# A change to a kernel

A Trainium2 kernel in raw Bass. Each change is traced through the code before it is run; then its result is given, and at the end why.

## The inputs

From the reference program:

~~~python
kernel_name = 'mk_seq_preln_d2_jaxref_r8_7530a3'
~~~

The reference program's inputs, by name, type and shape:

~~~text
L0_attn_h: float32 [4, 1024, 128]
L0_attn_Wqvk: float32 [128, 384]
L0_attn_Wo: float32 [128, 128]
L0_ffn_router_w: float32 [128, 8]
L0_ffn_gate_proj: float32 [8, 128, 352]
L0_ffn_up_proj: float32 [8, 128, 352]
L0_ffn_down_proj: float32 [8, 352, 128]
L1_attn_w_q: float32 [128, 128]
L1_attn_w_k: float32 [128, 32]
L1_attn_w_v: float32 [128, 32]
L1_attn_w_o: float32 [128, 128]
L1_attn_g: float32 [128]
L1_ffn_W1: float32 [128, 512]
L1_ffn_b1: float32 [512]
L1_ffn_quantum_phases: float32 [512]
L1_ffn_quantum_weights_real: float32 [512]
L1_ffn_quantum_weights_imag: float32 [512]
L1_ffn_W2: float32 [512, 128]
L1_ffn_b2: float32 [128]
~~~

## The kernel

This version passes the check below. Parts that the changes do not touch are left out, as marked.

~~~python
from contextlib import ExitStack
import numpy as np
import concourse.bass as bass
from concourse import mybir
F32 = mybir.dt.float32
BF16 = mybir.dt.bfloat16
ALU = mybir.AluOpType
ACT = mybir.ActivationFunctionType
AX = mybir.AxisListType.X
P = 128
B, S, D = 4, 1024, 128
H, HD, KV = 16, 8, 4
T = B * S // P
GT = 4
NG = T // GT
GW = GT * P
# ... lines 17 to 19 left out
FC = F1 // P
LN_EPS = 1e-5
RMS_EPS = float(np.finfo(np.float32).eps)
# ... lines 23 to 25 left out
SPL = 3
CROSS = SPL * SPL * HD
KROWS = CROSS + SPL
SLOTS = 4
PR = 8
HALF = 512
TWO_PI = 2.0 * np.pi
# ... lines 33 to 36 left out
AT_ONE = 1
class Chain:
    def __init__(self, eng, sem, own_wait=False):
        self.eng, self.sem, self.start, self.n, self.own_wait = eng, sem, 0, 0, own_wait
    def done(self, ins):
        self.n += 1
        ins.then_inc(self.sem, 1)
        self.eng.wait_ge(self.sem, self.start + self.n)
        if self.own_wait:
            self.eng.nop(nofuse=True)
    def loop(self, turn, each):
        self.first = self.start + self.n
        self.start, self.n = self.first + turn * each, 0
    def end_loop(self, turns, each):
        assert self.n == each, (self.n, each)
        self.start, self.n = self.first + turns * each, 0
# ... lines 53 to 94 left out
def build(nc, h_in, Wqvk, Wo0, router_w, gate_proj, up_proj, down_proj, w_q, w_k, w_v, w_o, g_rms,
          W1, b1, phases, w_real, w_imag, W2, b2, rope, out):
    q_parts = [nc.dram_tensor(f"q_parts{l}", (SPL, P, B * S), BF16, kind="Internal").ap() for l in range(2)]
    k_parts = [nc.dram_tensor(f"k_parts{l}", (SPL, r, B * S), BF16, kind="Internal").ap()
               for l, r in enumerate((P, KV * HD))]
    x_dram = h_in.rearrange("b (t p) d -> p (b t) d", p=P)
    out_dram = out.rearrange("b (t p) d -> p (b t) d", p=P)
    with ExitStack() as ctx:
        def sb(name, shape, dt=F32):
            return ctx.enter_context(nc.sbuf_tensor(name, shape, dt))
        def sem(name):
            return ctx.enter_context(nc.semaphore(name))
        x = sb("x", [P, T, D])
        attn = sb("attn", [P, T, D])
        v1 = sb("v1", [P, T, H * (HD + 1)])
        Q = sb("Q", [P, SLOTS, 4, S], BF16)
        K = sb("K", [P, SLOTS, 4, S], BF16)
        V = sb("V", [P, SLOTS, 8, 4 * (HD + 1)])
        probs = sb("probs", [P, PR, HALF])
# ... lines 114 to 119 left out
        spare = Q[:, :, :, :].rearrange("p s j n -> p (s j n)").bitcast(F32)
# ... lines 121 to 130 left out
        wqvk = sb("wqvk", [P, 3 * D])
        wo0 = sb("wo0", [P, D])
        wr = sb("wr", [P, E])
        wg = sb("wg", [P, E, F0])
        wu = sb("wu", [P, E, F0])
        wd = sb("wd", [P, len(FCH), E, D])
        wq1 = sb("wq1", [P, D])
        wk1 = sb("wk1", [P, KV * HD])
        wv1 = sb("wv1", [P, KV * HD])
        wo1 = sb("wo1", [P, D])
        gcol = sb("gcol", [P, 1])
        w1 = sb("w1", [P, F1])
        w2 = sb("w2", [P, FC, D])
        b1c = sb("b1c", [P, FC])
        th = sb("th", [P, FC])
        wrl = sb("wrl", [P, FC])
# ... lines 147 to 157 stand in the diff
        hT = sb("hT", [P, GW])
# ... lines 159 to 166 stand in the diff
        rb = sb("rb", [P, GT, E])
        rc = sb("rc", [P, GT, E])
        r1 = sb("r1", [P, GT])
        r2 = sb("r2", [P, GT])
        cmp1 = sb("cmp1", [P, GT, E, E])
        cmp2 = sb("cmp2", [P, GT, E, E])
        tc1 = sb("tc1", [P, FC])
        tc2 = sb("tc2", [P, FC])
        thr = sb("thr", [P, FC])
        thc = sb("thc", [P, FC])
        sin_th = sb("sin_th", [P, FC])
        cos_th = sb("cos_th", [P, FC])
        coef = sb("coef", [P, FC])
        argb = sb("argb", [P, FC])
        y = sb("y", [P, GT, D])
        ps = ctx.enter_context(nc.psum_tensor("ps", [P, 8, 512], F32))
# ... lines 183 to 196 stand in the diff
        pre = {n: sem("pre_" + n) for n in
               ("attn_staged", "a_turned", "a_ready", "wo_out", "stats", "rstd", "normed", "turned", "h_ready",
                "logits", "shifted", "exped", "weights")}
        moe = {n: sem("moe_" + n) for n in ("gate", "up", "silu", "mul", "down", "acc")}
        ff = {n: sem("ff_" + n) for n in
              ("attn_staged", "a_turned", "a_ready", "wo_out", "added", "stats", "rstd", "normed", "turned", "h_ready",
# ... lines 203 to 209 stand in the diff
            (w1[:, :], W1), (w2[:, :, :], W2.rearrange("(c p) d -> p c d", p=P)), (b1c[:, :], b1),
            (th[:, :], phases), (wrl[:, :], w_real), (wim[:, :], w_imag),
            (b2r[:, :], b2.rearrange("(a d) -> a d", a=1).broadcast_to([P, D])), (ropeT[:, :], rope),
        ]
        starting = [s[l][n] for l in range(2) for n in from_one] + [moe["down"]] + \
            [ff[n] for n in ("arg", "y_ready", "a_turned", "stored")]
        block = ctx.enter_context(nc.Block())
        def apart(eng):
# ... lines 218 to 237 stand in the diff
                        heads = heads[:, 4 * q:4 * q + 4, :] if l == 0 else heads[:, q:H:KV, :]
                        for r in range(SPL):
                            row = (a * SPL + r) * HD
                            sp.dma_start(Q[row:row + HD, q, :, :], heads).then_inc(loaded[l][q], 16)
                            keys = k_parts[l][r, :, bass.ts(b, S)].rearrange("(h i) n -> i h n", i=HD)
                            keys = keys[:, 4 * q:4 * q + 4, :] if l == 0 else keys[:, q:q + 1, :]
                            sp.dma_start(K[row:row + HD, q, 0:keys.shape[1], :], keys).then_inc(loaded[l][q], 16)
                    w = (HD + 1) * (4 if l == 0 else 1)
                    sp.dma_start(V[:, q, :, 0:w], v1[:, bass.ts(b, 8), w * q:w * q + w]).then_inc(loaded[l][q], 16)
                def negmax_rows(q, g):
                    sp.wait_ge(sl["negmaxT_ready"], g + 1)
# ... lines 249 to 255 stand in the diff
                negmax_rows(0, 0)
                def batch(b, final):
                    for q in range(4):
                        g = 4 * b + q
                        if q == 0 or not final:
                            sp.wait_ge(sl["o_turned"], 2 * g + AT_ONE)
                            load(b if q == 0 else b + 1, (q + 3) % 4)
                        if q < 3 or not final:
                            negmax_rows((q + 1) % 4, g + 1)
                with sp.Fori(0, B - 1) as b:
                    batch(b, False)
                batch(B - 1, True)
            with sp.Fori(0, NG) as u:
                sp.wait_ge(ff["y_ready"], u + 1 + AT_ONE)
                sp.dma_start(out_dram[:, bass.ts(u, GT), :], y[:, :, :]).then_inc(ff["stored"], 16)
            sp.wait_ge(ff["stored"], 16 * NG + AT_ONE)
        @block.gpsimd
        def _(pool):
            own = Chain(pool, pool_own, own_wait=True)
            own.done(pool.memset(ident[:, :], 0.0))
            own.done(pool.memset(identb[:, :], 0.0))
# ... lines 277 to 282 stand in the diff
            pool.affine_select(out=causal[:, :], in_=causal[:, :], compare_op=ALU.is_ge, fill=MASKED, base=0,
                               pattern=[[-1, P]], channel_multiplier=1).then_inc(consts, 1)
            pool.affine_select(out=lower[:, :, :], in_=lower[:, :, :], compare_op=ALU.is_ge, fill=1.0, base=0,
# ... lines 286 to 317 stand in the diff
                own.done(pool.tensor_scalar(turns[:, c, :], arg[:, c, :], 1.0, ROUND, ALU.mult, ALU.add))
                pool.tensor_scalar(turns[:, c, :], turns[:, c, :], -ROUND, 1.0,
                                   ALU.add, ALU.mult).then_inc(ff["turns"], 1)
            def add_b2(u):
                pool.wait_ge(ff["stored"], 16 * u + AT_ONE)
                pool.tensor_tensor(y[:, :, :], x[:, bass.ts(u, GT), :],
                                   b2r[:, :].unsqueeze(1).broadcast_to([P, GT, D]), ALU.add)\
                    .then_inc(ff["added"], 1)
            def feed_forward(u, before=True, now=True, following=True, more=True):
                for c in range(FC):
                    if now:
                        turn_counts(u, c)
                    if c == 2 and more:
# ... lines 331 to 336 left out
            with pool.Fori(0, NG - 3) as v:
                own.loop(v, 1 + FC)
                feed_forward(v + 1)
            own.end_loop(NG - 3, 1 + FC)
            feed_forward(NG - 2, more=False)
            feed_forward(NG - 1, following=False, more=False)
            feed_forward(NG, now=False, following=False, more=False)
        @block.tensor
        def _(pe):
            def turn(src, bank, done):
                for k in range(GT):
                    last = pe.transpose(ps[:, bank, k * P:(k + 1) * P], src[:, k, :], ident[:, :])
# ... lines 349 to 372 stand in the diff
                rows = HD + 1
                def pass_a(quad, slot, j, i):
                    n = 32 * quad + 8 * j + i
                    buf = score_a(i % 2)
                    kj = j if l == 0 else 0
                    if not isinstance(n, int) or n >= 2:
                        pe.wait_ge(sl["max_done"], n - 1)
                    w = hd.keys(i)
                    for c in range(0, w, 512):
                        e = min(c + 512, w)
                        diag = hd.causal and e == w
                        last = pe.matmul(buf[:, c:e], Q[0:CROSS, slot, j, i * P:(i + 1) * P],
                                         K[0:CROSS, slot, kj, c:e], start=True, stop=not diag)
                        if diag:
                            last = pe.matmul(buf[:, w - P:w], identb[:, :], causal[:, :],
                                             start=False, stop=True)
                    last.then_inc(sl["scores"], 1)
                def pass_b(g, q, m, j):
# ... lines 391 to 396 left out
                    last = pe.matmul(ps[:, 4 + j % 2, c:HALF], K[0:KROWS, q, kj, t * P:(t + 1) * P],
                                     Q[0:KROWS, q, j, h * HALF + c:(h + 1) * HALF], start=True, stop=not diag)
                    if diag:
                        last = pe.matmul(ps[:, 4 + j % 2, c:c + P], causal[:, :], identb[:, :],
                                         start=False, stop=True)
                    last.then_inc(sl["scoresT"], 1)
                def pv(g, q, m):
# ... lines 404 to 407 left out
                    for j in range(4):
# ... lines 409 to 411 left out
                        last = pe.matmul(ps[32 * j:32 * j + rows, PV_BANK, c:HALF],
# ... lines 413 to 422 left out
                def out_turn(g, h, turned_max):
# ... lines 424 to 426 left out
                    for k in range(4):
                        last = pe.transpose(ps[:, MISC, k * P:(k + 1) * P], oT[:, k * P:(k + 1) * P], ident[:, :])
# ... lines 429 to 463 left out
            def prepare(u, stage):
# ... lines 465 to 468 left out
                elif stage == 1:
                    pe.wait_ge(pre["a_ready"], u + 1)
                    pe.wait_ge(pre["weights"], u)
                    for k in range(GT):
                        last = pe.matmul(ps[:, 7, k * D:(k + 1) * D], aT[:, k * P:(k + 1) * P], wo0[:, :],
# ... lines 474 to 478 left out
                else:
                    pe.wait_ge(pre["h_ready"], u + 1)
                    for k in range(GT):
                        last = pe.matmul(ps[:, 7, k * E:(k + 1) * E], hT[:, k * P:(k + 1) * P], wr[:, :],
# ... lines 483 to 495 left out
            def down(u, e):
# ... lines 497 to 499 left out
                for k in range(GT):
                    for c, (f, w) in enumerate(FCH):
                        last = pe.matmul(ps[:, 4 + e % 2, k * D:(k + 1) * D],
# ... lines 503 to 513 left out
            def ff_prepare(u, stage):
# ... lines 515 to 517 left out
                elif stage == 1:
                    pe.wait_ge(ff["a_ready"], u + 1)
                    for k in range(GT):
                        pe.matmul(ps[:, 1, k * D:(k + 1) * D], aT[:, k * P:(k + 1) * P], wo1[:, :],
                                  start=True, stop=False)
                        last = pe.matmul(ps[:, 1, k * D:(k + 1) * D], aT[:, k * P:(k + 1) * P], ident[:, :],
# ... lines 524 to 535 left out
            def ff_out(u, c):
                pe.wait_ge(ff["relu"], FC * u + c + 1)
                if c == 0:
                    pe.wait_ge(ff["y_ready"], u + AT_ONE)
                for k in range(GT):
                    last = pe.matmul(ps[:, 6, k * D:(k + 1) * D], act1[:, c, k * P:(k + 1) * P], w2[:, c, :],
                                     start=(c == 0 and k == 0), stop=(c == FC - 1), skip_group_check=True)
                last.then_inc(ff["y_out"], 1)
            def feed_forward(u, before=True, now=True, following=True, more=True):
# ... lines 545 to 549 left out
                if more:
# ... lines 551 to 554 left out
                    ff_hidden(u, 2)
                if more:
                    ff_prepare(u + 2, 1)
                if now:
                    ff_hidden(u, 3)
                if before:
                    ff_out(u - 1, 2)
# ... lines 562 to 571 stand in the diff
                experts(u, True)
            experts(NG - 1, False)
            project(1)
            attention(1)
            for stage in range(3):
                ff_prepare(0, stage)
            for stage in range(2):
                ff_prepare(1, stage)
            feed_forward(0, before=False)
            with pe.Fori(0, NG - 3) as v:
                feed_forward(v + 1)
            feed_forward(NG - 2, more=False)
            feed_forward(NG - 1, following=False, more=False)
# ... lines 585 to 622 stand in the diff
                def negmax_copy(g):
                    act.wait_ge(sl["negmaxT_psum"], g + 1)
                    if not isinstance(g, int) or g > 0:
                        act.wait_ge(sl["negmax_rows"], 16 * SPL * g)
                    act.activation(negmaxT[:, :], ps[0:SPL * 32, MISC, 0:P // 2].bitcast(BF16),
                                   ACT.Copy).then_inc(sl["negmaxT_ready"], 1)
                negmax_copy(0)
                def batch(b, final):
                    for q in range(4):
                        g = 4 * b + q
                        for ev in hd.events:
                            if ev[0] == "B":
# ... lines 635 to 640 left out
                                act.activation(probs[:, (4 * m + j) % PR, c:HALF], ps[:, 4 + j % 2, c:HALF],
                                               ACT.Exp, scale=SCALE).then_inc(sl["exp_done"], 1)
                            elif ev[0] == "OC":
                                act.wait_ge(sl["pv_done"], G * g + hd.last_of_half[ev[1]] + 3)
                                act.activation(oT[:, :], ps[:, PV_BANK, :], ACT.Copy)\
                                    .then_inc(sl["o_copied"], 1)
# ... lines 647 to 651 left out
            def prepare(u, stage):
                if stage == 0:
                    act.wait_ge(pre["a_turned"], u + 1)
                    act.activation(aT[:, :], ps[:, 6, :], ACT.Copy).then_inc(pre["a_ready"], 1)
                elif stage == 2:
                    act.wait_ge(pre["turned"], u + 1)
                    act.wait_ge(pre["logits"], u)
                    act.activation(hT[:, :], ps[:, 6, :], ACT.Copy)
                    act.activation(hT_all[:, bass.ts(u, GW)], ps[:, 6, :], ACT.Copy).then_inc(pre["h_ready"], 1)
# ... lines 661 to 663 left out
            def experts(u, more):
                for e in range(E):
                    for c, (f, w) in enumerate(FCH):
                        n = 3 * (E * u + e) + c
                        par = (3 * e + c) % 2
                        act.wait_ge(moe["gate"], n + 1)
                        act.wait_ge(moe["mul"], n + 1)
# ... lines 671 to 677 stand in the diff
            with act.Fori(0, NG - 1) as u:
                experts(u, True)
            experts(NG - 1, False)
            project(1)
            attention(1)
            def ff_prepare(u, stage):
                if stage == 0:
                    act.wait_ge(ff["a_turned"], u + 1 + AT_ONE)
                    act.activation(aT[:, :], ps[:, 0, :], ACT.Copy).then_inc(ff["a_ready"], 1)
                else:
                    act.wait_ge(ff["turned"], u + 1)
                    act.activation(hT_all[:, bass.ts(u, GW)], ps[:, 7, :], ACT.Copy).then_inc(ff["h_ready"], 1)
            def hidden(u, c):
# ... lines 691 to 693 left out
                act.activation(arg[:, c, :], ps[:, 2 + c, :], ACT.Identity, bias=argb[:, c:c + 1],
                               scale=0.1 / TWO_PI).then_inc(ff["arg"], 1)
                act.activation(hid[:, c, :], ps[:, 2 + c, :], ACT.Identity, bias=b1c[:, c:c + 1])\
                    .then_inc(ff["hid"], 1)
            def sines(u, c):
                act.wait_ge(ff["reduced"], FC * u + c + 1)
                act.activation(arg[:, c, :], arg[:, c, :], ACT.Sin, scale=2.0 * PI_IN).then_inc(ff["sine"], 1)
# ... lines 701 to 724 left out
            with act.Fori(0, NG - 3) as v:
                feed_forward(v + 1)
            feed_forward(NG - 2, more=False)
            feed_forward(NG - 1, following=False, more=False)
            feed_forward(NG, now=False, following=False, more=False)
        @block.vector
# ... lines 731 to 737 stand in the diff
            def reduce_angle(dst, src):
                own.done(dve.tensor_scalar(tc1[:, :], src, 1.0 / TWO_PI, ROUND, ALU.mult, ALU.add))
                own.done(dve.tensor_scalar(tc1[:, :], tc1[:, :], ROUND, None, ALU.subtract))
# ... lines 741 to 759 stand in the diff
                    last = dve.bn_stats(stats[:, k, :], x[:, u * GT + k, :])
                own.done(last)
                apart(dve)
                for k in range(GT):
                    last = dve.bn_aggr(mv[:, k, :], stats[:, k, :])
                last.then_inc(ready, 1)
            def normalise(u, rstd_ready, dst, done):
                dve.wait_ge(rstd_ready, u + 1)
                for k in range(GT):
                    last = dve.tensor_scalar(dst[:, k, :], x[:, u * GT + k, :], mv[:, k, 0:1], rstd[:, k:k + 1],
                                             ALU.subtract, ALU.mult)
# ... lines 771 to 810 stand in the diff
                    n = 32 * quad + 8 * j + i
                    dve.wait_ge(sl["scores"], n + 1)
                    dve.tensor_reduce(rowmax[:, par, 8 * j + i:8 * j + i + 1], score_a(i % 2)[:, 0:hd.keys(i)],
                                      AX, ALU.max).then_inc(sl["max_done"], 1)
                def negmax_split(g, par):
                    dve.wait_ge(sl["max_done"], 32 * g + 32)
                    if not isinstance(g, int) or g > 0:
                        dve.wait_ge(sl["negmaxT_psum"], g)
                    mx = rowmax[:, par, :]
                    own.done(dve.tensor_scalar(negmax[:, 0, :], mx, -1.0, None, ALU.mult))
                    own.done(dve.scalar_tensor_tensor(negrest[:, :], mx, -1.0, negmax[:, 0, :],
                                                      ALU.mult, ALU.subtract))
                    own.done(dve.tensor_copy(negmax[:, 1, :], negrest[:, :]))
                    dve.tensor_tensor(negmax[:, 2, :], negrest[:, :], negmax[:, 1, :], ALU.subtract)\
                        .then_inc(sl["negmax_ready"], 1)
                def normalise_out(g, b, q, h):
                    dve.wait_ge(sl["o_turned"], 2 * g + h + 1 + AT_ONE)
# ... lines 828 to 832 left out
                    dve.tensor_tensor(dst, o[:, :, :, 0:HD], rden[:, :, :].unsqueeze(3).broadcast_to([P, 4, 4, HD]),
                                      ALU.mult).then_inc(sl["attn_done"], 1)
# ... lines 835 to 854 left out
                per = 4 * (3 + 2)
# ... lines 856 to 860 left out
            def prepare(u, stage):
# ... lines 862 to 870 left out
                elif stage == 3:
# ... lines 872 to 893 left out
                    dve.tensor_tensor(ew[:, bass.ts(u, GT), :], rc[:, :, :], over_e(r2[:, :]), ALU.mult)\
                        .then_inc(pre["weights"], 1)
            def multiply(u, e):
                for c, (f, w) in enumerate(FCH):
                    n = 3 * (E * u + e) + c
                    par = (3 * e + c) % 2
                    if c == 0 and e:
                        dve.wait_ge(moe["down"], E * u + e - 1 + AT_ONE)
                    dve.wait_ge(moe["silu"], n + 3)
                    dve.wait_ge(moe["up"], n + 1)
                    dve.tensor_tensor(acts[0:w, e % 2, c, :], ps[0:w, 2 + par, :], gated[0:w, par, :], ALU.mult)\
                        .then_inc(moe["mul"], 1)
            def accumulate(u, e):
                n = E * u + e
                dve.wait_ge(moe["down"], n + 1 + AT_ONE)
                dve.wait_ge(moe["acc"], n + 2)
                if e == 0:
                    dve.wait_ge(pre["weights"], u + 1)
                for k in range(GT):
                    xs = x[:, u * GT + k, :]
                    last = dve.scalar_tensor_tensor(xs, ps[:, 4 + e % 2, k * D:(k + 1) * D],
                                                    ew[:, u * GT + k, e:e + 1], xs, ALU.mult, ALU.add)
                last.then_inc(moe["acc"], 1)
            def experts(u, more):
                for e in range(E):
                    multiply(u, e)
                    if e:
                        accumulate(u, e - 1)
                    if more and e in (0, 3):
                        prepare(u + 1, e // 2)
# ... lines 924 to 931 stand in the diff
                prepare(0, stage)
            chain = 2 + 11
            with dve.Fori(0, NG - 1) as u:
                own.loop(u, chain)
                experts(u, True)
            own.end_loop(NG - 1, chain)
            experts(NG - 1, False)
            dve.wait_ge(moe["acc"], E * NG + 2)
            project(1)
            attention(1)
            dve.wait_ge(s[1]["attn_done"], 2 * NQ + AT_ONE)
            def ff_prepare(u, stage):
                if stage == 0:
                    dve.wait_ge(ff["a_turned"], u + AT_ONE)
                    dve.tensor_copy(tokens[:, :, :], attn[:, bass.ts(u, GT), :]).then_inc(ff["attn_staged"], 1)
# ... lines 947 to 951 left out
                else:
                    dve.wait_ge(ff["stats"], u + 1)
                    if not isinstance(u, int) or u > 0:
                        dve.wait_ge(ff["turned"], u)
                    normalise(u, ff["rstd"], tokens2, ff["normed"])
            def reduced(u, c):
                dve.wait_ge(ff["turns"], FC * u + c + 1)
                dve.tensor_tensor(arg[:, c, :], arg[:, c, :], turns[:, c, :], ALU.subtract)\
                    .then_inc(ff["reduced"], 1)
# ... lines 961 to 1000 left out
def rope_table():
    i = np.arange(HD)
    theta = np.power(np.float32(10000.0), (-2.0 * (i // 2) / HD).astype(np.float32))
# ... lines 1004 to 1006 left out
    return np.ascontiguousarray(np.tile(factor.T, (H, 1)), dtype=np.float32)
# ... lines 1008 to 1023 left out
~~~

## The check

Each version is built for the chip and then run in the instruction-level simulator with its race detector on. The run must end, and the outputs must be finite and agree with the reference within bounds. A version can fail by a data race, a semaphore race, a deadlock, NaN or inf, wrong values, a read of memory that it has not written, or a refusal by the build. The simulator fills memory that was never written with NaN and refuses most reads of bytes that still belong to an earlier tile. The race detector takes semaphore waits and drains, with what follows from them, as order. Queue order serves between TensorE's matmuls and transposes, except in the row-tile case below; on another engine it does not order a compute instruction's write after an earlier compute instruction's read, whatever the distance. It also counts as data races, when nothing orders them, two engines on one PSUM bank and 32-partition quadrant, reads included; two matmuls from different row tiles of one tiling mode into one bank and quadrant; and two Pool instructions in which different Q7 cores both read or both write the same 16 partitions, the cores being counted from each operand's start partition. A wait on an engine's compute instruction covers its earlier compute instructions. Most reads of SBUF or PSUM bytes last written under another tensor's name are refused, padding included.

## Change 1, to the kernel above

~~~diff
--- before.py
+++ after.py
@@ -147,11 +147,16 @@
         wim = sb("wim", [P, FC])
         b2r = sb("b2r", [P, D])
         ropeT = sb("ropeT", [P, S])
+        stats_all = sb("stats_all", [P, T, 6])
+        mv_all = sb("mv_all", [P, T, 2])
+        rstd_all = sb("rstd_all", [P, T])
+        rtmp_all = sb("rtmp_all", [P, T])
+        rms_all = sb("rms_all", [P, T])
+        power_all = sb("power_all", [P, T])
         stats = sb("stats", [P, GT, 6])
         mv = sb("mv", [P, GT, 2])
         rstd = sb("rstd", [P, GT])
         rtmp = sb("rtmp", [P, GT])
-        rms = sb("rms", [P, GT])
         power = sb("power", [P, GT])
         tokens = sb("tokens", [P, GT, D])
         tokens2 = sb("tokens2", [P, GT, D])
@@ -159,8 +164,8 @@
         aT = sb("aT", [P, GW])
         qk32 = probs[:, 0:2, :]
         rest = probs[:, 2:4, :]
-        parts = probs[:, 4:7, :].rearrange("p a n -> p (a n)").bitcast(BF16)\
-            .rearrange("p (a c n) -> p a c n", a=2, c=SPL)
+        parts = spare[:, B * S:B * S + 2 * SPL * GW].bitcast(BF16)\
+            .rearrange("p (two a c n) -> p two a c n", two=2, a=2, c=SPL)
         ew = sb("ew", [P, T, E])
         lower = sb("lower", [P, E, E])
         ra = sb("ra", [P, GT, E])
@@ -183,14 +188,15 @@
         def score_a(n):
             return ps[:, 2 * n:2 * n + 2, :].rearrange("p b n -> p (b n)")
         PV_BANK, MISC = 6, 7
-        x_in, w_in = sem("x_in"), sem("w_in")
+        x_in = [sem(f"x_in{b}") for b in range(B)]
+        wqvk_in, w_in = sem("wqvk_in"), sem("w_in")
         consts = sem("consts")
         vec, pool_own = sem("vector_own"), sem("gpsimd_own")
         names = ("normed", "turned", "h_ready", "stats_ready", "rstd_ready", "q_out", "k_out", "v_out", "qk_sb",
-                 "v_taken", "split_done", "parts_written", "scores", "max_done", "negmax_ready", "negmaxT_psum",
+                 "v_taken", "hi_done", "rest_done", "mid_done", "split_done", "parts_written", "scores", "max_done", "negmax_ready", "negmaxT_psum",
                  "negmaxT_ready", "negmax_rows", "scoresT", "exp_done", "pv_done", "o_copied", "o_turned",
                  "attn_done")
-        from_one = ("h_ready", "v_out", "qk_sb", "v_taken", "split_done", "parts_written", "o_copied", "o_turned",
+        from_one = ("qk_sb", "v_taken", "rest_done", "split_done", "parts_written", "o_copied", "o_turned",
                     "attn_done")
         s = [{n: sem(f"{n}{l}") for n in names} for l in range(2)]
         loaded = [[sem(f"loaded{l}_{k}") for k in range(SLOTS)] for l in range(2)]
@@ -203,7 +209,7 @@
                "hidden", "arg", "hid", "turns", "reduced", "sine", "mixed", "relu", "y_out", "y_ready", "stored")}
         theta = {n: sem("theta_" + n) for n in ("reduced", "sines", "coef")}
         weights = [
-            (wqvk[:, :], Wqvk), (wo0[:, :], Wo0), (wr[:, :], router_w),
+            (wo0[:, :], Wo0), (wr[:, :], router_w),
             (wg[:, :, :], gate_proj.rearrange("e d f -> d e f")), (wu[:, :, :], up_proj.rearrange("e d f -> d e f")),
             *[(wd[0:w, c, :, :], down_proj[:, f:f + w, :].rearrange("e f d -> f e d")) for c, (f, w) in enumerate(FCH)],
             (wq1[:, :], w_q), (wk1[:, :], w_k), (wv1[:, :], w_v), (wo1[:, :], w_o), (gcol[:, :], g_rms),
@@ -218,20 +224,26 @@
             eng.nop(nofuse=True)
         @block.sync
         def _(sp):
-            sp.dma_start(x[:, :, :], x_dram).then_inc(x_in, 16)
+            for b in range(B):
+                tiles = slice(b * (T // B), (b + 1) * (T // B))
+                sp.dma_start(x[:, tiles, :], x_dram[:, tiles, :]).then_inc(x_in[b], 16)
             for semaphore in starting:
                 sp.sem_inc(semaphore, 1)
+            for l in range(2):
+                sp.sem_inc(s[l]["parts_written"], 32)
             sp.sem_inc(ff["y_out"], FC)
             for l in range(2):
                 sl = s[l]
                 rows_k = P if l == 0 else KV * HD
-                with sp.Fori(0, NG) as u:
-                    sp.wait_ge(sl["split_done"], 2 * u + 2 + AT_ONE)
-                    sp.dma_start(q_parts[l][:, :, bass.ts(u, GW)].rearrange("c p n -> p c n"),
-                                 parts[:, 0, :, :]).then_inc(sl["parts_written"], 16)
-                    sp.dma_start(k_parts[l][:, :, bass.ts(u, GW)].rearrange("c p n -> p c n"),
-                                 parts[0:rows_k, 1, :, :]).then_inc(sl["parts_written"], 16)
-                sp.wait_ge(sl["parts_written"], 32 * NG + AT_ONE)
+                with sp.Fori(0, NG // 2) as v:
+                    for half in range(2):
+                        u = 2 * v + half
+                        sp.wait_ge(sl["split_done"], 2 * u + 2 + AT_ONE)
+                        sp.dma_start(q_parts[l][:, :, bass.ts(u, GW)].rearrange("c p n -> p c n"),
+                                     parts[:, half, 0, :, :]).then_inc(sl["parts_written"], 16)
+                        sp.dma_start(k_parts[l][:, :, bass.ts(u, GW)].rearrange("c p n -> p c n"),
+                                     parts[0:rows_k, half, 1, :, :]).then_inc(sl["parts_written"], 16)
+                sp.wait_ge(sl["parts_written"], 32 * NG + 32 + AT_ONE)
                 def load(b, q):
                     for a in range(SPL):
                         heads = q_parts[l][a, :, bass.ts(b, S)].rearrange("(h i) n -> i h n", i=HD)
@@ -249,7 +261,7 @@
                     for c in range(SPL):
                         sp.dma_start(Q[CROSS + c:CROSS + c + 1, q, :, :].rearrange("c j (i n) -> c (j i) n", n=P),
                                      negmaxT[32 * c:32 * c + 32, :]).then_inc(sl["negmax_rows"], 16)
-                sp.wait_ge(consts, 6)
+                sp.wait_ge(consts, 5)
                 sp.wait_ge(sl["v_taken"], NG + AT_ONE)
                 for q in range(3):
                     load(0, q)
@@ -277,6 +289,7 @@
             own.done(pool.memset(causal[:, :], 0.0))
             own.done(pool.memset(lower[:, :, :], 0.0))
             own.done(pool.memset(power[:, :], -0.5))
+            own.done(pool.memset(power_all[:, :], -0.5))
             for m in (ident, identb):
                 pool.affine_select(out=m[:, :], in_=m[:, :], compare_op=ALU.not_equal, fill=1.0, base=0,
                                    pattern=[[-1, P]], channel_multiplier=1).then_inc(consts, 1)
@@ -286,32 +299,33 @@
                                pattern=[[-1, E], [1, E]], channel_multiplier=0).then_inc(consts, 1)
             own.done(pool.memset(v1[:, :, :], 1.0))
             pool.memset(K[64:96, :, :, :], 1.0).then_inc(consts, 1)
-            def inverse(ready, done, u, with_rms=False):
+            def inverse(ready, done, u):
                 pool.wait_ge(ready, u + 1)
                 apart(pool)
-                if not with_rms:
-                    own.done(pool.tensor_scalar(rtmp[:, :], mv[:, :, 1], LN_EPS, 1.0, ALU.add, ALU.mult))
-                    pool.tensor_tensor(rstd[:, :], rtmp[:, :], power[:, :], ALU.pow).then_inc(done, 1)
+                own.done(pool.tensor_scalar(rtmp[:, :], mv[:, :, 1], LN_EPS, 1.0, ALU.add, ALU.mult))
+                pool.tensor_tensor(rstd[:, :], rtmp[:, :], power[:, :], ALU.pow).then_inc(done, 1)
+            def inverse_all(l):
+                pool.wait_ge(s[l]["stats_ready"], NG)
+                apart(pool)
+                var = mv_all[:, :, 1]
+                own.done(pool.tensor_scalar(rtmp_all[:, :], var, LN_EPS, 1.0, ALU.add, ALU.mult))
+                if l == 0:
+                    pool.tensor_tensor(rstd_all[:, :], rtmp_all[:, :], power_all[:, :], ALU.pow)\
+                        .then_inc(s[l]["rstd_ready"], 1)
                     return
-                own.done(pool.tensor_scalar(rtmp[:, :], mv[:, :, 1], LN_EPS, 1.0, ALU.add, ALU.mult))
-                own.done(pool.tensor_tensor(rms[:, :], rtmp[:, :], power[:, :], ALU.pow))
-                own.done(pool.tensor_tensor(rtmp[:, :], mv[:, :, 1], rms[:, :], ALU.mult))
-                own.done(pool.tensor_tensor(rtmp[:, :], rtmp[:, :], rms[:, :], ALU.mult))
-                own.done(pool.tensor_scalar(rtmp[:, :], rtmp[:, :], RMS_EPS, 1.0, ALU.add, ALU.mult))
-                own.done(pool.tensor_tensor(rtmp[:, :], rtmp[:, :], power[:, :], ALU.pow))
-                pool.tensor_tensor(rstd[:, :], rms[:, :], rtmp[:, :], ALU.mult).then_inc(done, 1)
-            with pool.Fori(0, NG) as u:
-                own.loop(u, 1)
-                inverse(s[0]["stats_ready"], s[0]["rstd_ready"], u)
-            own.end_loop(NG, 1)
+                own.done(pool.tensor_tensor(rms_all[:, :], rtmp_all[:, :], power_all[:, :], ALU.pow))
+                own.done(pool.tensor_tensor(rtmp_all[:, :], var, rms_all[:, :], ALU.mult))
+                own.done(pool.tensor_tensor(rtmp_all[:, :], rtmp_all[:, :], rms_all[:, :], ALU.mult))
+                own.done(pool.tensor_scalar(rtmp_all[:, :], rtmp_all[:, :], RMS_EPS, 1.0, ALU.add, ALU.mult))
+                own.done(pool.tensor_tensor(rtmp_all[:, :], rtmp_all[:, :], power_all[:, :], ALU.pow))
+                pool.tensor_tensor(rstd_all[:, :], rms_all[:, :], rtmp_all[:, :], ALU.mult)\
+                    .then_inc(s[l]["rstd_ready"], 1)
+            inverse_all(0)
             with pool.Fori(0, NG) as u:
                 own.loop(u, 1)
                 inverse(pre["stats"], pre["rstd"], u)
             own.end_loop(NG, 1)
-            with pool.Fori(0, NG) as u:
-                own.loop(u, 6)
-                inverse(s[1]["stats_ready"], s[1]["rstd_ready"], u, True)
-            own.end_loop(NG, 6)
+            inverse_all(1)
             def turn_counts(u, c):
                 pool.wait_ge(ff["arg"], FC * u + c + 1 + AT_ONE)
                 apart(pool)
@@ -349,24 +363,35 @@
                 last.then_inc(done, 1)
             def project(l):
                 sl = s[l]
-                with pe.Fori(0, NG) as u:
+                if l == 0:
+                    wq, wv, wk = (wqvk[:, n * D:(n + 1) * D] for n in range(3))
+                    rk, wd_v = P, D
+                else:
+                    wq, wk, wv, rk, wd_v = wq1[:, :], wk1[:, :], wv1[:, :], KV * HD, KV * HD
+                read = sl["rest_done"] if l == 0 else sl["qk_sb"]
+                def turned(u, half):
                     pe.wait_ge(sl["normed"], u + 1)
-                    pe.wait_ge(sl["h_ready"], u + AT_ONE)
-                    turn(tokens, 0, sl["turned"])
-                    pe.wait_ge(sl["h_ready"], u + 1 + AT_ONE)
-                    pe.wait_ge(sl["qk_sb"], 2 * u + AT_ONE)
-                    pe.wait_ge(sl["v_taken"], u + AT_ONE)
-                    if l == 0:
-                        wq, wv, wk = (wqvk[:, n * D:(n + 1) * D] for n in range(3))
-                        rk, wd_v = P, D
-                    else:
-                        wq, wk, wv, rk, wd_v = wq1[:, :], wk1[:, :], wv1[:, :], KV * HD, KV * HD
-                    pe.matmul(ps[:, 1, :], wq, hT[:, :], start=True, stop=True).then_inc(sl["q_out"], 1)
-                    pe.matmul(ps[0:rk, 2, :], wk, hT[:, :], start=True, stop=True).then_inc(sl["k_out"], 1)
+                    turn(tokens, 4 * half, sl["turned"])
+                def projected(u, half):
+                    h, bank = (hT, aT)[half], 4 * half
+                    pe.wait_ge(sl["h_ready"], u + 1)
+                    if not isinstance(u, int) or u >= 2:
+                        pe.wait_ge(read, 2 * u - 2 + AT_ONE)
+                        pe.wait_ge(sl["v_taken"], u - 1 + AT_ONE)
+                    pe.matmul(ps[:, bank + 1, :], wq, h[:, :], start=True, stop=True).then_inc(sl["q_out"], 1)
+                    pe.matmul(ps[0:rk, bank + 2, :], wk, h[:, :], start=True, stop=True).then_inc(sl["k_out"], 1)
                     for k in range(GT):
-                        last = pe.matmul(ps[:, 3, k * wd_v:(k + 1) * wd_v], hT[:, k * P:(k + 1) * P], wv,
+                        last = pe.matmul(ps[:, bank + 3, k * wd_v:(k + 1) * wd_v], h[:, k * P:(k + 1) * P], wv,
                                          start=True, stop=True)
                     last.then_inc(sl["v_out"], 1)
+                turned(0, 0)
+                turned(1, 1)
+                projected(0, 0)
+                with pe.Fori(0, NG // 2 - 1) as v:
+                    for half in range(2):
+                        turned(2 * v + half + 2, half)
+                        projected(2 * v + half + 1, 1 - half)
+                projected(NG - 1, 1)
             def attention(l):
                 sl, hd = s[l], LAYERS[l]
                 G, nB = hd.G, 4 * hd.G
@@ -562,10 +587,11 @@
                     ff_out(u - 1, 3)
                 if now:
                     ff_out(u, 0)
-            pe.wait_ge(consts, 6)
-            pe.wait_ge(w_in, 16 * len(weights))
+            pe.wait_ge(consts, 5)
+            pe.wait_ge(wqvk_in, 16)
             project(0)
             attention(0)
+            pe.wait_ge(w_in, 16 * len(weights))
             for stage in range(4):
                 prepare(0, stage)
             with pe.Fori(0, NG - 1) as u:
@@ -585,38 +611,56 @@
             feed_forward(NG, now=False, following=False, more=False)
         @block.scalar
         def _(act):
+            act.dma_start(wqvk[:, :], Wqvk).then_inc(wqvk_in, 16)
             for dst, src in weights:
                 act.dma_start(dst, src).then_inc(w_in, 16)
             act.sem_inc(moe["silu"], 2)
             for l in range(2):
                 act.sem_inc(s[l]["exp_done"], 2)
-            act.wait_ge(consts, 6)
-            act.wait_ge(w_in, 16 * len(weights))
-            act.wait_ge(theta["reduced"], 1)
-            act.activation(sin_th[:, :], thr[:, :], ACT.Sin).then_inc(theta["sines"], 1)
-            act.activation(cos_th[:, :], thc[:, :], ACT.Sin).then_inc(theta["sines"], 1)
             def project(l):
                 sl = s[l]
-                with act.Fori(0, NG) as u:
+                nh = H if l == 0 else KV
+                rows = (P, P if l == 0 else KV * HD)
+                def input_of(u, half):
+                    h = (hT, aT)[half]
                     act.wait_ge(sl["turned"], u + 1)
-                    act.wait_ge(sl["v_out"], u + AT_ONE)
+                    if not isinstance(u, int) or u >= 2:
+                        act.wait_ge(sl["v_out"], u - 1)
                     if l == 0:
-                        act.activation(hT[:, :], ps[:, 0, :], ACT.Copy).then_inc(sl["h_ready"], 1)
+                        act.activation(h[:, :], ps[:, 4 * half, :], ACT.Copy).then_inc(sl["h_ready"], 1)
                     else:
-                        act.activation(hT[:, :], ps[:, 0, :], ACT.Copy, scale=gcol[:, 0:1])\
+                        act.activation(h[:, :], ps[:, 4 * half, :], ACT.Copy, scale=gcol[:, 0:1])\
                             .then_inc(sl["h_ready"], 1)
-                    if l == 0:
-                        act.wait_ge(sl["split_done"], 2 * u + AT_ONE)
-                        act.wait_ge(sl["q_out"], u + 1)
-                        act.activation(qk32[:, 0, :], ps[:, 1, :], ACT.Copy).then_inc(sl["qk_sb"], 1)
-                        act.wait_ge(sl["k_out"], u + 1)
-                        act.activation(qk32[:, 1, :], ps[:, 2, :], ACT.Copy).then_inc(sl["qk_sb"], 1)
-                    nh = H if l == 0 else KV
-                    act.wait_ge(sl["v_out"], u + 1 + AT_ONE)
+                def body(u, half, more):
+                    act.wait_ge(sl["parts_written"], 32 * u + AT_ONE)
+                    for n in range(2):
+                        r = rows[n]
+                        if l == 0:
+                            act.wait_ge(sl[("q_out", "k_out")[n]], u + 1)
+                            src = ps[0:r, 4 * half + 1 + n, :]
+                        else:
+                            act.wait_ge(sl["qk_sb"], 2 * u + n + 1 + AT_ONE)
+                            src = qk32[0:r, n, :]
+                        act.activation(parts[0:r, half, n, 0, :], src, ACT.Copy).then_inc(sl["hi_done"], 1)
+                    if more:
+                        input_of(u + 2, half)
+                    act.wait_ge(sl["v_out"], u + 1)
                     act.activation(v1[:, bass.ts(u, GT), 0:nh * (HD + 1)]
                                    .rearrange("p t (h i) -> p t h i", i=HD + 1)[:, :, :, 0:HD],
-                                   ps[:, 3, 0:GT * nh * HD].rearrange("p (t h i) -> p t h i", t=GT, i=HD),
+                                   ps[:, 4 * half + 3, 0:GT * nh * HD].rearrange("p (t h i) -> p t h i", t=GT, i=HD),
                                    ACT.Copy).then_inc(sl["v_taken"], 1)
+                    for n in range(2):
+                        r = rows[n]
+                        act.wait_ge(sl["rest_done"], 2 * u + n + 1 + AT_ONE)
+                        act.activation(parts[0:r, half, n, 1, :], rest[0:r, n, :], ACT.Copy)\
+                            .then_inc(sl["mid_done"], 1)
+                for half in range(2):
+                    input_of(half, half)
+                with act.Fori(0, NG // 2 - 1) as v:
+                    for half in range(2):
+                        body(2 * v + half, half, True)
+                for half in range(2):
+                    body(NG - 2 + half, half, False)
             def attention(l):
                 sl, hd = s[l], LAYERS[l]
                 G, nB = hd.G, 4 * hd.G
@@ -671,7 +715,11 @@
                         act.activation(gated[0:w, par, :], ps[0:w, par, :], ACT.Silu).then_inc(moe["silu"], 1)
                     if more and e in (1, 5, 7):
                         prepare(u + 1, e // 2)
+            act.wait_ge(consts, 5)
             project(0)
+            act.wait_ge(theta["reduced"], 1)
+            act.activation(sin_th[:, :], thr[:, :], ACT.Sin).then_inc(theta["sines"], 1)
+            act.activation(cos_th[:, :], thc[:, :], ACT.Sin).then_inc(theta["sines"], 1)
             attention(0)
             for stage in range(4):
                 prepare(0, stage)
@@ -731,7 +779,6 @@
         def _(dve):
             own = Chain(dve, vec)
             dve.sem_inc(moe["mul"], 2)
-            dve.memset(ps[:, PV_BANK, :], 0.0).then_inc(consts, 1)
             dve.sem_inc(moe["acc"], 2)
             for l in range(2):
                 dve.sem_inc(s[l]["pv_done"], 2)
@@ -741,19 +788,19 @@
                 own.done(dve.scalar_tensor_tensor(tc2[:, :], tc1[:, :], -C1, src, ALU.mult, ALU.add))
                 own.done(dve.scalar_tensor_tensor(tc2[:, :], tc1[:, :], -C2, tc2[:, :], ALU.mult, ALU.add))
                 own.done(dve.tensor_scalar(dst, tc2[:, :], PI_IN, -PI_IN, ALU.min, ALU.max))
-            dve.wait_ge(w_in, 16 * len(weights))
-            reduce_angle(thr[:, :], th[:, :])
-            own.done(dve.tensor_scalar(thc[:, :], thr[:, :], float(np.pi / 2), None, ALU.add))
-            own.done(dve.scalar_tensor_tensor(argb[:, :], b1c[:, :], 0.1, thr[:, :], ALU.mult, ALU.add))
-            own.done(dve.tensor_scalar(argb[:, :], argb[:, :], 1.0 / TWO_PI, None, ALU.mult))
-            reduce_angle(thc[:, :], thc[:, :])
-            dve.tensor_copy(thc[:, :], thc[:, :]).then_inc(theta["reduced"], 1)
-            dve.wait_ge(theta["sines"], 2)
-            own.done(dve.tensor_tensor(cos_th[:, :], cos_th[:, :], wrl[:, :], ALU.mult))
-            own.done(dve.tensor_tensor(sin_th[:, :], sin_th[:, :], wim[:, :], ALU.mult))
-            own.done(dve.tensor_tensor(cos_th[:, :], cos_th[:, :], sin_th[:, :], ALU.add))
-            own.done(dve.scalar_tensor_tensor(coef[:, :], cos_th[:, :], 0.1, wim[:, :], ALU.mult, ALU.mult))
-            CH_STATS = 4
+            def phases_terms():
+                dve.wait_ge(w_in, 16 * len(weights))
+                reduce_angle(thr[:, :], th[:, :])
+                own.done(dve.tensor_scalar(thc[:, :], thr[:, :], float(np.pi / 2), None, ALU.add))
+                own.done(dve.scalar_tensor_tensor(argb[:, :], b1c[:, :], 0.1, thr[:, :], ALU.mult, ALU.add))
+                own.done(dve.tensor_scalar(argb[:, :], argb[:, :], 1.0 / TWO_PI, None, ALU.mult))
+                reduce_angle(thc[:, :], thc[:, :])
+                dve.tensor_copy(thc[:, :], thc[:, :]).then_inc(theta["reduced"], 1)
+                dve.wait_ge(theta["sines"], 2)
+                own.done(dve.tensor_tensor(cos_th[:, :], cos_th[:, :], wrl[:, :], ALU.mult))
+                own.done(dve.tensor_tensor(sin_th[:, :], sin_th[:, :], wim[:, :], ALU.mult))
+                own.done(dve.tensor_tensor(cos_th[:, :], cos_th[:, :], sin_th[:, :], ALU.add))
+                own.done(dve.scalar_tensor_tensor(coef[:, :], cos_th[:, :], 0.1, wim[:, :], ALU.mult, ALU.mult))
             def statistics(u, ready):
                 apart(dve)
                 for k in range(GT):
@@ -771,40 +818,55 @@
                 last.then_inc(done, 1)
             def project(l):
                 sl = s[l]
+                rows = (P, P if l == 0 else KV * HD)
+                for b in range(B):
+                    if l == 0:
+                        dve.wait_ge(x_in[b], 16)
+                        apart(dve)
+                    with dve.Fori(0, T // B) as t:
+                        dve.bn_stats(stats_all[:, t + b * (T // B), :], x[:, t + b * (T // B), :])
+                own.done(dve.nop(nofuse=True))
+                with dve.Fori(0, NG) as u:
+                    for k in range(GT):
+                        last = dve.bn_aggr(mv_all[:, u * GT + k, :], stats_all[:, u * GT + k, :])
+                    last.then_inc(sl["stats_ready"], 1)
                 def norm(u):
-                    statistics(u, sl["stats_ready"])
-                    dve.wait_ge(sl["stats_ready"], u + 1)
-                    dve.wait_ge(sl["turned"], u)
-                    normalise(u, sl["rstd_ready"], tokens, sl["normed"])
-                def split(u, half):
-                    rows = (P, P if l == 0 else KV * HD)
+                    if not isinstance(u, int) or u > 0:
+                        dve.wait_ge(sl["turned"], u)
+                    for k in range(GT):
+                        last = dve.tensor_scalar(tokens[:, k, :], x[:, u * GT + k, :], mv_all[:, u * GT + k, 0:1],
+                                                 rstd_all[:, bass.ds(u * GT + k, 1)], ALU.subtract, ALU.mult)
+                    last.then_inc(sl["normed"], 1)
+                def body(u, half, more):
+                    src = [ps[0:rows[n], 4 * half + 1 + n, :] for n in range(2)]
                     if l == 1:
                         for n, out_sem in enumerate(("q_out", "k_out")):
                             dve.wait_ge(sl[out_sem], u + 1)
-                            r = rows[n]
-                            dve.wait_ge(sl["split_done"], 2 * u + AT_ONE)
-                            dve.tensor_tensor(qk32[0:r, n, :], ps[0:r, 1 + n, :], ropeT[0:r, half * GW:(half + 1) * GW], ALU.mult)\
-                                .then_inc(sl["qk_sb"], 1)
-                    dve.wait_ge(sl["parts_written"], 32 * u + AT_ONE)
+                            dve.wait_ge(sl["rest_done"], 2 * u + AT_ONE)
+                            dve.tensor_tensor(qk32[0:rows[n], n, :], src[n], ropeT[0:rows[n], half * GW:(half + 1) * GW],
+                                              ALU.mult).then_inc(sl["qk_sb"], 1)
+                            src[n] = qk32[0:rows[n], n, :]
+                        if more:
+                            norm(u + 2)
+                    dve.wait_ge(sl["split_done"], 2 * u + AT_ONE)
                     for n in range(2):
-                        r = rows[n]
-                        dve.wait_ge(sl["qk_sb"], 2 * u + n + 1 + AT_ONE)
-                        a, z, pt = qk32[0:r, n, :], rest[0:r, n, :], parts[0:r, n]
-                        own.done(dve.tensor_copy(pt[:, 0, :], a))
-                        own.done(dve.tensor_tensor(z, a, pt[:, 0, :], ALU.subtract))
-                        own.done(dve.tensor_copy(pt[:, 1, :], z))
-                        dve.tensor_tensor(pt[:, 2, :], z, pt[:, 1, :], ALU.subtract).then_inc(sl["split_done"], 1)
+                        dve.wait_ge(sl["hi_done"], 2 * u + n + 1)
+                        dve.tensor_tensor(rest[0:rows[n], n, :], src[n], parts[0:rows[n], half, n, 0, :], ALU.subtract)\
+                            .then_inc(sl["rest_done"], 1)
+                    if l == 0 and more:
+                        norm(u + 2)
+                    for n in range(2):
+                        dve.wait_ge(sl["mid_done"], 2 * u + n + 1)
+                        dve.tensor_tensor(parts[0:rows[n], half, n, 2, :], rest[0:rows[n], n, :],
+                                          parts[0:rows[n], half, n, 1, :], ALU.subtract).then_inc(sl["split_done"], 1)
+                dve.wait_ge(sl["rstd_ready"], 1)
                 norm(0)
-                per = 2 * 7
+                norm(1)
                 with dve.Fori(0, NG // 2 - 1) as v:
-                    own.loop(v, per)
                     for half in range(2):
-                        norm(2 * v + half + 1)
-                        split(2 * v + half, half)
-                own.end_loop(NG // 2 - 1, per)
-                norm(NG - 1)
-                split(NG - 2, 0)
-                split(NG - 1, 1)
+                        body(2 * v + half, half, True)
+                for half in range(2):
+                    body(NG - 2 + half, half, False)
             def attention(l):
                 sl, hd = s[l], LAYERS[l]
                 def row_max(quad, j, i, par):
@@ -924,8 +986,8 @@
                 accumulate(u, E - 1)
                 if more:
                     prepare(u + 1, 3)
-            dve.wait_ge(x_in, 16)
             project(0)
+            phases_terms()
             attention(0)
             dve.wait_ge(s[0]["attn_done"], 2 * NQ + AT_ONE)
             for stage in range(4):
~~~

### Trace

1. Hunks in order.
 - Buffers: adds `stats_all`, `mv_all`, `rstd_all`, `rtmp_all`, `rms_all` and `power_all`, and drops `rms`.
 - `parts` moves from `probs` to `spare` (Q bytes) with two halves.
 - Semaphores: `x_in` becomes four; `wqvk_in`, `hi_done`, `rest_done`, `mid_done` are new; `h_ready` and `v_out` lose their head start.
 - `weights` drops `wqvk`.
 - sync: four x loads, `parts_written` +32, a two-half DMA loop, a final wait 32 higher, `consts` 5.
 - gpsimd: `power_all` memset, `inverse_all`.
 - tensor: two-buffered `project` on banks 0-3 and 4-7, later `w_in` wait.
 - scalar: own `wqvk` load, `input_of`/`body`, Sin calls moved.
 - vector: PV_BANK memset gone, phase terms moved, statistics batched, a new split.

2. Space and shape of `parts`. Q holds 4·4·1024 bf16, which is 8192 fp32. The slice is 4096 to 7168, 3072 fp32 or 6144 bf16, and 2·2·3·512 = 6144. It fits. The growth is 768+256+4·128 = 1536 bytes minus 16; the total cannot be formed because allocations are left out. Other aliases of `spare` are in left-out lines.

3. `consts`. ident, identb, causal, lower and the K memset give 5. Waits of 5 match. The K increment follows the completed `v1` memset, so scalar's write of `v1` is ordered.

4. Does losing the memset leave bank 6 unwritten? scalar copies all of `ps[:, PV_BANK, :]`, while pv writes 9 rows per quadrant. The new `projected(u, 1)` writes `ps[0:rk, 6, :]` with rk = 128 in layer 0, all 512 columns. Bank 6 is fully written and finite before attention(0).

5. PE `project`, first trips. `turned(0,0)` bank 0, `turned(1,1)` bank 4, `projected(0,0)` banks 1,2,3 from hT. v=0: `turned(2,0)` rewrites bank 0, after `h_ready` 1 was awaited; `projected(1,1)`; `turned(3,1)` rewrites bank 4 after `h_ready` 2; `projected(2,0)` waits `read` >= 3, which is one head start plus both of u=0, and `v_taken` >= 2. In layer 0 `rest_done` follows `hi_done`, so both readers of banks 1 and 2 are covered. Last: `projected(7,1)` waits 13 = 1+2·6. Correct.

6. hT and aT. `input_of(u+2)` waits `v_out` >= u+1, the end of projected(u), whose v matmuls are its last. Closed. Scalar reads bank 1, then vector reads it after `hi_done` 1; scalar is then on bank 2. No bank is shared at once.

7. Deadlock? Vector body(0) needs `hi_done` 2, from scalar after `q_out` and `k_out` 1. It then writes norm(2), PE turns it, and scalar's `input_of(2)` passes. Mid needs `rest_done` 3, already given. Layer 1 puts norm(u+2) before the rest step, with `qk_sb` already signalled. No cycle.

8. qk32 and rest in layer 1. qk32 is rewritten after `rest_done` >= 2u+1, which followed `hi_done`; rest is rewritten after `split_done` >= 2u+1, which followed `mid_done`. Both scalar reads are covered.

9. Moved weight waits. Scalar reads `gcol` in project(1) without its own `w_in` wait, but `theta["reduced"]` comes after vector's `w_in` wait. PE waits `w_in` before prepare(0, 0). `rstd_all` is read after `rstd_ready` >= 1, and inverse_all waits all 8 `stats_ready`.

10. bn_stats to bn_aggr. `own.done(dve.nop(nofuse=True))` puts the increment on a nop. The Trainium skill's PSUM page says a nop's increment is not a completion signal, since the sequencer waits only for dispatch. On the chip the statistics of the last tiles are therefore not fenced by it, though the first aggregate reads tiles 0-3, far behind. If the checker treats the nop as an ordinary vector instruction, the wait covers the loads before it; otherwise this is a data race on `stats_all`. It remains open.

11. `parts_written`. It starts at 1+32 = 33. Scalar's body waits `32 * u + AT_ONE`: u=0 needs 1, u=1 needs 33, u=2 needs 65. Each u issues two DMAs of 16. Does 65 mean both DMAs of u=0 have landed? The DMAs of u=1 are issued after `split_done` >= 5. That needs scalar body(1), whose wait of 33 passes at the start, and vector body(1), which waits on `hi_done`, `mid_done` and its own counters, among others. Nothing on that path waits for u=0's DMAs. SP itself has no `parts_written` wait inside the loop. All four DMAs, worth 64, can thus be in flight when scalar waits for 32 of them.

12. Same question with numbers: q of u=0 lands (49), the other engines land their part of k of u=0 and one of them its part of q of u=1 (65), and one engine still reads `parts[..., 0, 1, ...]` for k of u=0. Scalar then passes and rewrites half 0. The skill's DMA page says completion is not FIFO per issuing engine, and warns that two in-flight DMAs on one semaphore can fill a wait meant for the first. The old code used one buffer, and its split of u+1 waited for all DMAs of u, so only one pair was ever in flight. Middle trip u=4: needs 129 with u=2 and u=3 pairs in flight, the same fault.

13. Final SP wait: 32·8+33 = 289, the whole total, sound. Loads into Q and the attention banks follow from it and from `v_taken` 9. Layer 1 repeats step 11.

14. Weighing. The double buffer allows two pairs in flight on one counting semaphore, so the wait of 65 can be met by different increments. That is a semaphore race visible from u=2, with the overwrite of `parts` as its consequence. The nop fence in step 10 is the rival and comes earlier, but depends on how the nop's increment is taken. The forecast is a semaphore race on `parts_written`.

Verdict before the run: it fails with a semaphore race (chance of passing: 27 in 100).

### Result

The version failed with a data race.

~~~text
RaceCondition: Single-core race (core 0)
READ(stats_all) without proper synchronization with prior op WRITE(stats_all) which is DVE instruction #1, but this READ is only synchronized with DVE instructions through #0.
Prior Instruction I-13515 : DVE BNStats out=[dt.float32@stats_all_set:R[DVE_tmp_13526][[192, 128], [1, 6]]] in=[dt.float32@x_set:R[DVE_tmp_13520][[4096, 128], [1, 128]]] 
Current Instruction I-13609 : DVE BNStatsAggregate out=[dt.float32@mv_all_set:R[DVE_tmp_13622][[64, 128], [1, 2]]] in=[dt.float32@stats_all_set:R[DVE_tmp_13616][[192, 128], [1, 6]]] 
~~~

## Trying a fix

Step 10 found it: the `BNStats` write of `stats_all`, DVE instruction #1, is unfenced from the aggregate, synchronized only through #0. The last `bn_stats` must carry the increment. Steps 11 and 12's `parts_written` race also stands, so SP must wait for earlier pairs before issuing another.

~~~diff
--- before.py
+++ after.py
@@ -239,4 +239,5 @@
                     for half in range(2):
                         u = 2 * v + half
+                        sp.wait_ge(sl["parts_written"], 32 * u + 32 + AT_ONE)
                         sp.wait_ge(sl["split_done"], 2 * u + 2 + AT_ONE)
                         sp.dma_start(q_parts[l][:, :, bass.ts(u, GW)].rearrange("c p n -> p c n"),
@@ -824,7 +825,8 @@
                         dve.wait_ge(x_in[b], 16)
                         apart(dve)
-                    with dve.Fori(0, T // B) as t:
+                    with dve.Fori(0, T // B - (1 if b == B - 1 else 0)) as t:
                         dve.bn_stats(stats_all[:, t + b * (T // B), :], x[:, t + b * (T // B), :])
-                own.done(dve.nop(nofuse=True))
+                own.done(dve.bn_stats(stats_all[:, T - 1, :], x[:, T - 1, :]))
+                apart(dve)
                 with dve.Fori(0, NG) as u:
                     for k in range(GT):
~~~

The peeled tile 31 carries a completion increment that covers the 31 earlier loads of statistics, with one chain count as before. SP's new wait is 33 at u=0, already supplied, then 65 after the first pair; each pair's increments thus follow those that scalar counts, and no cycle arises because SP waits only for issued DMAs. The remaining risk is a hidden fault in the two-half projection or in left-out aliases of `spare`. Chance of passing: 71 in 100.

The patched version failed with a data race.

~~~text
RaceCondition: Serialization hazard (Pool instruction with Q7 core 0 writing SBUF partitions 64-79 then Pool instruction with Q7 core 4 writing SBUF partitions 64-79): the earlier instruction is Pool instruction #17 and engine Pool is only synchronized with Pool instructions through #16 when the current instruction issues; two Q7 cores both reading, or both writing, the same 16 SBUF partitions at the same time can corrupt data and hang the Pool engine (seen on trn2 hardware). Make the Pool engine wait for the earlier instruction's completion before it issues the current one.
Earlier instruction:
I-869 :  PL Memset out=[dt.bfloat16@K_set+1048576:[[16384, 32], [1, 16384]]] mode=Const constant=16256  update:S[consts]++1
Current instruction:
[cut]
~~~

### A second try, on top of the first

The `stats_all` fault is gone, and no `parts_written` race was reported; another fault that the first hid now shows. The message names Pool's `K[64:96, :, :, :]` memset, Pool instruction #17: its core 0 writes partitions 64-79. A later Pool write over all partitions gives those to core 4, with order only through #16. The current instruction is cut; it is likely `inverse_all(0)`'s first `tensor_scalar`, into `rtmp_all`. Pool waits there for `stats_ready`, which vector reaches after only `x_in` and its own work. Before the change, vector's statistics followed `theta["sines"]` 2, and scalar gave that after `consts` 6. Moving the phase terms behind `project(0)` removed this indirect wait. Pool must await the memset's own increment, the fifth of `consts`, before its next compute instruction.

~~~diff
--- before.py
+++ after.py
@@ -301,4 +301,6 @@
             own.done(pool.memset(v1[:, :, :], 1.0))
             pool.memset(K[64:96, :, :, :], 1.0).then_inc(consts, 1)
+            pool.wait_ge(consts, 5)
+            apart(pool)
             def inverse(ready, done, u):
                 pool.wait_ge(ready, u + 1)
~~~

All five `consts` increments come from Pool instructions issued before the new wait: two identity selects, `causal`, `lower` and the K memset. It must therefore be met, and it orders the partition 64-79 writes. No other engine has to act first, so no deadlock arises. Space and counts stay as they were. The remaining risk is a further hidden fault later in the two-half projection, in the first attention, or through left-out aliases of `spare`. Chance of passing: 75 in 100.

The patched version passed the check.

The run confirms the peeled `bn_stats` and the Pool wait on `consts` in the patched version, which was not run on a chip. Each supplies a real completion, so the patch cures both reported faults. The new SP wait on `parts_written` closes the race of steps 11 and 12 by the counts, but no run reported that race or tested this line alone. It gives up two pairs of DMAs in flight; the two halves and the batched statistics stay.

## Why change 1 failed

The Trainium skill's PSUM page gives the first rule: a nop runs on the sequencer, which waits for earlier instructions to be dispatched, not completed. An increment on it fences no `bn_stats`.

The second fault follows the rule of the skill's GPSIMD page that consecutive Pool instructions are no barrier between Q7 cores. The check counts the cores from each operand's start partition. Two Pool writes that reach the same 16 partitions through different cores therefore need a completion wait or an explicit drain between them. Before the change the indirect wait through `theta["sines"]` supplied it. The later Pool instruction is cut from the message, so that it is the first `tensor_scalar` of `inverse_all(0)` is inferred from the printed code. The message says that this hazard was seen on trn2 hardware; the next paragraph speaks only of the first fault.

On a chip harm is unlikely, not run: tile t's aggregate follows its bn_stats with 31 other vector operations between, and the VectorE page measured, for other instructions, that one intervening operation removes the stale read. It gives no guarantee. The passing kernel before the change had `own.done(last)` on a real bn_stats.

The trace in hindsight. Step 10 reached the place and quoted the rule, then left it open: "If the checker treats the nop as an ordinary vector instruction, the wait covers the loads before it". The check's line "A wait on an engine's compute instruction covers its earlier compute instructions" does not help, since a nop's increment is no completion. The step also spoke only of "the statistics of the last tiles"; the nop fences none of them.

Step 14 then ranked it below `parts_written`, though it is present on every schedule and runs before any split. The verdict should have been the data race.

Step 11 holds: pairs u=0 and u=1 can both be in flight, and the increments of u=1 are ordered neither after scalar's wait of 65 nor after the increments of u=0. Nothing is ordered across the DMA engines, so increments of u=1 from some engines can fill the count while another engine still reads for u=0. That is a real fault by the settled order of DMAs, though no run showed it. In the patched version SP waits for every earlier pair before it issues the next.

Step 3 used the K memset's increment only to order scalar's write of `v1`, and step 9 followed the moved weight waits to scalar and PE only. Neither asked what the moved `theta["sines"]` wait had ordered for Pool, so the second reported fault was missed.

To carry over. When a change batches producers and fences them once on the same engine, check that the awaited increment sits on the last producing instruction, on a later compute instruction of that engine, or on a drain after it, and not on a trailing nop; when it moves a wait, check what that wait ordered indirectly on other engines.
